# A change to a kernel

A Trainium2 kernel in raw Bass. Each change is traced through the code before it is run; then its result is given, and at the end why.

## The inputs

From the reference program:

~~~python
kernel_name = 'mk_decoder_preln_d1_seqx_r8_6a9439'
~~~

The reference program's inputs, by name, type and shape:

~~~text
x: float32 [4, 256, 128]
ctx_1024: float32 [4, 64, 128]
L0_attn_w_qkv: float32 [128, 384]
L0_attn_ln_w: float32 [128]
L0_attn_w_proj: float32 [128, 128]
L0_xattn_ln_gamma: float32 [128]
L0_xattn_ln_beta: float32 [128]
L0_xattn_w_q: float32 [128, 1024]
L0_xattn_w_kv: float32 [128, 2048]
L0_xattn_w_out: float32 [1024, 128]
L0_xattn_b_out: float32 [128]
L0_xattn_gate: float32 [1]
L0_ffn_router_w: float32 [16, 128]
L0_ffn_bias: float32 [16]
L0_ffn_gate_w: float32 [16, 128, 128]
L0_ffn_up_w: float32 [16, 128, 128]
L0_ffn_down_w: float32 [16, 128, 128]
L0_ffn_sh_gate_w: float32 [128, 256]
L0_ffn_sh_up_w: float32 [128, 256]
L0_ffn_sh_down_w: float32 [256, 128]
~~~

## The kernel

This version passes the check below. Parts that the changes do not touch are left out, as marked.

~~~python
from contextlib import ExitStack
import concourse.bass as bass
from concourse import mybir
F32 = mybir.dt.float32
F32R = mybir.dt.float32r
ALU = mybir.AluOpType
ACT = mybir.ActivationFunctionType
AX = mybir.AxisListType
P = 128
QUAD = 32
def decoder_layer(
    nc: bass.Bass,
    x_in: bass.AP,
    ctx_in: bass.AP,
    w_qkv: bass.AP,
    ln_w: bass.AP,
    w_proj: bass.AP,
    gamma: bass.AP,
    beta: bass.AP,
    w_q: bass.AP,
    w_kv: bass.AP,
    w_out: bass.AP,
# ... lines 23 to 33 left out
):
    B, T, D = x_in.shape
    NT = B * T // P
    TPB = T // P
    LS = 32
    HD = 8
    H1 = D // HD
    NR = 4
    NG = P // LS
    HR = H1 // NR
    VA = HR * (HD + 1)
    CTX = ctx_in.shape[1]
    INNER = w_q.shape[1]
    DH = 64
    H2 = INNER // DH
    NPAIR = H2 // 2
    E, _, F = gate_w.shape
    NSH = sh_gate_w.shape[1] // F
    NE = E + NSH
    NGRP = 4
    EPG = E // NGRP
    TOPK = 4
    CHUNK = 512
    NCH = B * T // CHUNK
    TPC = CHUNK // P
    LN_EPS = 1e-5
    RMS_EPS = 1e-6
    NEG = -3.0e38
    assert D == P and F == P and CTX == 64 and HR == 4 and NR * QUAD == P and LS == QUAD
    with ExitStack() as ctx:
        def sb(name, shape, dt=F32):
            return ctx.enter_context(nc.sbuf_tensor(name, shape, dt))
        def sem(name):
            return ctx.enter_context(nc.semaphore(name))
        bank = [ctx.enter_context(nc.psum_tensor(f"bank{i}", [P, 512], F32)) for i in range(4, 8)]
        wide = ctx.enter_context(nc.psum_tensor("wide", [P, 4, 512], F32))
# ... lines 70 to 115 left out
        yn = sb("yn", [P, H1, HD])
        yT = sb("yT", [P, P])
        ctxT = sb("ctxT", [P, B, CTX])
        wqT = sb("wqT", [P, NPAIR, D])
        k2 = sb("k2", [P, 2, B, 2, CTX])
        v2 = sb("v2", [P, 2, B, 2, CTX])
        qk_fold = sb("qk_fold", [P, B, NPAIR, 2 * CTX])
        vo_fold = sb("vo_fold", [P, NPAIR, B, D])
        xn2T = sb("xn2T", [P, 2, P])
        s2 = sb("s2", [P, 2, H2, CTX])
        mx2 = sb("mx2", [P, 2, H2])
        p2 = sb("p2", [P, 2, H2, CTX])
        sum2 = sb("sum2", [P, 2, H2])
        rs2 = sb("rs2", [P, 2, H2])
        p2T = sb("p2T", [P, NPAIR, P])
        xb = sb("xb", [P, 2, D])
        x3T = sb("x3T", [P, 2, P])
        x3hi = sb("x3hi", [P, NT * P], F32R)
        x3lo = sb("x3lo", [P, NT * P], F32R)
        eneg = sb("eneg", [P, NT, E])
        score = sb("score", [P, NT, E])
# ... lines 137 to 142 left out
        r_g = sb("r_g", [P, 6, NT, NGRP])
        cmp_a = sb("cmp_a", [P, NT, NGRP, NGRP])
        cmp_b = sb("cmp_b", [P, NT, NGRP, NGRP])
        lower = sb("lower", [P, NGRP, NGRP])
        top8 = sb("top8", [P, NT, 8])
        need = sb("need", [P, NT])
        wsum = sb("wsum", [P, NT])
        combine = sb("combine", [P, NT, E])
        ones_col = sb("ones_col", [P, 1])
        sil = p2[:, :, :, :].rearrange("p b h k -> p (b h k)")[:, 0:2 * CHUNK].rearrange("p (b n) -> p b n", b=2)
        act = s2[:, :, :, :].rearrange("p b h k -> p (b h k)")[:, 0:3 * CHUNK].rearrange("p (b n) -> p b n", b=3)
        x_in_s = [sem(f"x_loaded{i}") for i in range(NT)]
        wqkv_l = sem("wqkv_loaded")
        small_l = sem("small_loaded")
        row_l = sem("row_loaded")
        rw_l = sem("router_loaded")
        ctx_l = sem("ctx_loaded")
        wq_l = sem("wq_loaded")
        wkv_l = sem("wkv_loaded")
        wout_l = sem("wout_loaded")
# ... lines 163 to 196 left out
        p1_s = sem("exp1")
# ... lines 198 to 205 left out
        res1_s = sem("residual1")
# ... lines 207 to 212 left out
        p2_s = sem("exp2")
        sum2_s = sem("sum2")
        rs2_s = sem("rs2")
        pn2_s = sem("p2_normed")
        p2T_s = sem("p2_transposed")
# ... lines 218 to 220 left out
        res2_s = sem("residual2")
# ... lines 222 to 227 left out
        rwT_s = sem("rwT_copied")
        lg_s = sem("logits")
        eneg_s = sem("exp_logits")
        route = sem("route_step")
        comb_s = sem("combine_ready")
# ... lines 233 to 239 left out
        VCOL, KCOL = 2 * P, 2 * D
        OUT2 = bank[5]
        PT2 = [bank[6], bank[7]]
        order = list(range(E, NE)) + list(range(E))
        chunks = [(e, c) for e in order for c in range(NCH)]
        NK = len(chunks)
        units = [("ctx", 0), ("wq", 0), ("wq", 1)]
        for j in range(NPAIR):
            units += [("kv", j), ("A", j), ("VW", j)]
        unit_no = {u: n for n, u in enumerate(units)}
        SKEW = 2
        STEPS = NT + SKEW
        per_step = -(-len(units) // NT)
        def units_of(i):
            return units[i * per_step:(i + 1) * per_step] if i < NT else []
        block = ctx.enter_context(nc.Block())
        @block.sync
        def _(sp):
            xt = x_in.rearrange("b (n p) d -> (b n) p d", p=P)
            sp.dma_start(x[:, 0, :], xt[0]).then_inc(x_in_s[0], 16)
            sp.dma_start(wqkv_sb[:, :], w_qkv).then_inc(wqkv_l, 16)
            sp.dma_start(x[:, 1, :], xt[1]).then_inc(x_in_s[1], 16)
            sp.dma_start(ctx_sb[:, :, :], ctx_in.rearrange("(n c) s d -> (c s) n d", c=2)).then_inc(ctx_l, 16)
            sp.dma_start(lnw_col[:, :], ln_w.rearrange("(p o) -> p o", o=1)).then_inc(small_l, 16)
            sp.dma_start(gamma_col[:, :], gamma.rearrange("(p o) -> p o", o=1)).then_inc(small_l, 16)
            sp.dma_start(beta_col[:, :], beta.rearrange("(p o) -> p o", o=1)).then_inc(small_l, 16)
            sp.dma_start(row[:, 0:D], b_out.rearrange("(o d) -> o d", o=1)).then_inc(row_l, 16)
            sp.dma_start(row[:, D:D + E], router_bias.rearrange("(o d) -> o d", o=1)).then_inc(row_l, 16)
            sp.dma_start(row[:, D + E:D + E + 1], gate.rearrange("(o d) -> o d", o=1)).then_inc(row_l, 16)
            sp.dma_start(wq_sb[:, :], w_q).then_inc(wq_l, 16)
            sp.dma_start(wkv_sb[:, :], w_kv).then_inc(wkv_l, 16)
            sp.dma_start(wproj_sb[:, :], w_proj).then_inc(wproj_l, 16)
            sp.dma_start(wout_sb[:, :, :], w_out.rearrange("(j p) d -> p j d", p=P)).then_inc(wout_l, 16)
            for t in range(2, NT):
                sp.dma_start(x[:, t, :], xt[t]).then_inc(x_in_s[t], 16)
            sp.dma_start(rw_sb[:, :], router_w).then_inc(rw_l, 16)
            sp.dma_start(gu_w[:, 0, E:NE, :], sh_gate_w.rearrange("d (e f) -> d e f", f=F)).then_inc(gu_l[0], 16)
            sp.dma_start(gu_w[:, 1, E:NE, :], sh_up_w.rearrange("d (e f) -> d e f", f=F)).then_inc(gu_l[0], 16)
            for n in range(2):
                es = slice(n * E // 2, (n + 1) * E // 2)
                sp.dma_start(gu_w[:, 0, es, :], gate_w[es].rearrange("e d f -> d e f")).then_inc(gu_l[n + 1], 16)
                sp.dma_start(gu_w[:, 1, es, :], up_w[es].rearrange("e d f -> d e f")).then_inc(gu_l[n + 1], 16)
            sp.dma_start(dn_w[:, E:NE, :], sh_down_w.rearrange("(e f) d -> f e d", f=F)).then_inc(dn_l, 16)
            sp.dma_start(dn_w[:, 0:E, :], down_w.rearrange("e f d -> f e d")).then_inc(dn_l, 16)
            ot = out.rearrange("b (n p) d -> (b n) p d", p=P)
            for t in range(NT):
                sp.wait_ge(acc_s, NT * (NE - 1) + t + 1)
                sp.dma_start(ot[t], x[:, t, :]).then_inc(stored, 16)
            sp.wait_ge(stored, 16 * NT)
        @block.gpsimd
        def _(pool):
# ... lines 291 to 319 left out
            pool.partition_broadcast(rowb[:, :], row[:, :], P).then_inc(rowb_r, 1)
            def rsqrt_var(n, t, scale, eps):
                pool.wait_ge(mv_s[n], t + 1)
                pool.tensor_scalar(ve[:, n, t, :], mv[:, n, t, 1:2], scale, eps, ALU.mult, ALU.add).then_inc(ve_s[n], 1)
                pool.wait_ge(ve_s[n], t + 1)
                pool.tensor_tensor(rstd[:, n, t, :], ve[:, n, t, :], half[:, 0:1], ALU.pow).then_inc(rstd_s[n], 1)
            def rms(t):
                pool.wait_ge(ss_s, 2 * (t + 1))
                pool.tensor_scalar(ms[:, t, :], ss[:, t, :], 1.0 / D, RMS_EPS, ALU.mult, ALU.add).then_inc(ms_s, 1)
                pool.wait_ge(ms_s, t + 1)
                pool.tensor_tensor(rqk[:, t, :], ms[:, t, :], half[:, :], ALU.pow).then_inc(rqk_s, 1)
            split = [0]
            def split_weights(n):
                for e in order[split[0]:split[0] + n]:
                    part = 0 if e >= E else 1 + e // (E // 2)
                    pool.wait_ge(gu_l[part], 32)
                    pool.tensor_copy(gu_hi[:, :, e, :], gu_w[:, :, e, :]).then_inc(wsplit_hi, 1)
                    pool.wait_ge(wsplit_hi, split[0] + 1)
                    pool.tensor_tensor(gu_lo[:, :, e, :], gu_w[:, :, e, :], gu_hi[:, :, e, :].bitcast(F32),
                                       ALU.subtract).then_inc(wsplit_lo, 1)
                    split[0] += 1
            def norm_p2(t):
                pool.wait_ge(rs2_s, t + 1)
                pool.tensor_tensor(p2[:, t % 2, :, :], p2[:, t % 2, :, :],
                                   rs2[:, t % 2, :].unsqueeze(2).to_broadcast([P, H2, CTX]),
                                   ALU.mult).then_inc(pn2_s, 1)
            def add_bias(t):
                pool.wait_ge(res1_s, t + 1)
                if t >= 2:
                    pool.wait_ge(res2_s, t - 1)
                pool.tensor_tensor(xb[:, t % 2, :], x[:, t, :], bias_out[:, :], ALU.add).then_inc(xb_s, 1)
            rsqrt_var(0, 0, 1.0, LN_EPS)
            for i in range(2 * STEPS):
                if i + 1 < NT:
                    rsqrt_var(0, i + 1, 1.0, LN_EPS)
                if i < NT:
                    rms(i)
                    if i == 1:
                        pool.wait_ge(tg_r, 1)
                        pool.tensor_scalar(bias_out[:, :], rowb[:, 0:D], tgate[:, :], None, ALU.mult).then_inc(bo_r, 1)
                        pool.wait_ge(bo_r, 1)
                if 3 <= i < NT + 3:
                    split_weights(2)
                if NT + 3 <= i < 2 * NT + 3:
                    rsqrt_var(2, i - NT - 3, 1.0, LN_EPS)
                if NT <= i < 2 * NT:
                    rsqrt_var(1, i - NT, 1.0 + LN_EPS, LN_EPS * LN_EPS)
                if NT + 1 <= i < 2 * NT + 1:
                    norm_p2(i - NT - 1)
                if NT <= i < 2 * NT:
                    add_bias(i - NT)
            split_weights(NE - split[0])
        @block.scalar
        def _(sc):
            sc.wait_ge(rowb_r, 1)
            sc.activation(tgate[:, :], rowb[:, D + E:D + E + 1], ACT.Tanh).then_inc(tg_r, 1)
            def copy_xnT(t):
                sc.wait_ge(xT_s[0], t + 1)
                if t >= 2:
                    sc.wait_ge(v_s, t - 1)
                sc.copy(xnT[:, t % 2, :], T1[:, 0:P]).then_inc(xnT_s, 1)
            def squares(t):
                sc.wait_ge(qk_s, t + 1)
                for n in range(2):
                    if t >= 1:
                        sc.wait_ge(ss_s, 2 * t)
                    sc.activation(sq[:, n, :], QK[:, n * D:(n + 1) * D], ACT.Square,
                                  accum_out=ss[:, t, n:n + 1]).then_inc(ss_s, 1)
            def scale_qk(t):
                sc.wait_ge(rqk_s, t + 1)
                if t >= 2:
                    sc.wait_ge(qTp_s, t - 1)
                for n in range(2):
                    sc.activation(qkn[:, t % 2, n, :], QK[:, n * D:(n + 1) * D], ACT.Copy,
                                  scale=rqk[:, t, n:n + 1]).then_inc(qkn_s, 1)
            def copy_v(t):
                sc.wait_ge(v_s, t + 1)
                if t == 0:
                    sc.wait_ge(const_r, NG + HR)
                if t >= 3:
                    sc.wait_ge(y1_s, t - 2)
                for h in range(HR):
                    qs = slice(QUAD * h, QUAD * (h + 1))
                    sc.copy(vbd[qs, t % 3, :, :, h, 0:HD],
                            T1[qs, VCOL:VCOL + P].rearrange("p (g r d) -> p g r d", g=NG, r=NR)).then_inc(vbd_s, 1)
            def copy_qT(t):
                sc.wait_ge(qTp_s, t + 1)
                if t == 0:
                    sc.wait_ge(hm_r, 3)
                if t >= 2:
                    sc.wait_ge(S1_s, t - 1)
                sc.activation(qT[:, t % 2, :], T1[:, P:2 * P], ACT.Copy, scale=wq_col[:, :]).then_inc(qT_s, 1)
            def exp1(t):
                sc.wait_ge(sub1_s, t + 1)
                if t >= 2:
                    sc.wait_ge(p1T_s, t - 1)
                sc.activation(p1[:, t % 2, :], s1[:, t % 2, :, :].rearrange("p h k -> p (h k)"), ACT.Exp).then_inc(p1_s, 1)
            def copy_p1T(t):
                sc.wait_ge(p1T_s, t + 1)
                if t >= 1:
                    sc.wait_ge(y1_s, t)
                sc.copy(p1T[:, :, :].rearrange("p r q -> p (r q)"), PV[:, :]).then_inc(p1Tc_s, 1)
            def copy_yT(t):
                sc.wait_ge(yTp_s, t + 1)
                if t >= 1:
                    sc.wait_ge(o1_s, t)
                sc.copy(yT[:, :], PV[:, 2 * P:3 * P]).then_inc(yT_s, 1)
            def copy_fold(u):
                kind, j = u
                n = unit_no[u]
                sc.wait_ge(f_ready, n + 1)
                if kind == "ctx":
                    sc.copy(ctxT[:, :, :].rearrange("p b s -> p (b s)"), FOLD[:, 0:B * CTX]).then_inc(f_copied, 1)
                elif kind == "wq":
                    sc.activation(wqT[:, 4 * j:4 * j + 4, :].rearrange("p j d -> p (j d)"), FOLD[:, :], ACT.Copy,
                                  scale=float(DH) ** -0.5).then_inc(f_copied, 1)
                elif kind == "kv":
                    if j == 0:
                        sc.wait_ge(zeroed, 9)
                    for m, dst in enumerate((k2, v2)):
                        for h in range(2):
                            hs = slice(DH * h, DH * (h + 1))
                            last = sc.copy(dst[hs, j % 2, :, h, :],
                                           FOLD[hs, m * B * CTX:(m + 1) * B * CTX].rearrange("p (b s) -> p b s", b=B))
                    last.then_inc(f_copied, 1)
                elif kind == "A":
                    sc.copy(qk_fold[:, :, j, :], FOLD[:, :].rearrange("p (b s) -> p b s", b=B)).then_inc(f_copied, 1)
                else:
                    sc.activation(vo_fold[:, j, :, :].rearrange("p b d -> p (b d)"), FOLD[:, :], ACT.Copy,
                                  scale=tgate[:, :]).then_inc(f_copied, 1)
            def copy_xn2T(t):
                sc.wait_ge(xT_s[1], t + 1)
                if t == 0:
                    sc.wait_ge(small_l, 48)
                if t >= 2:
                    sc.wait_ge(S2_s, t - 1)
                sc.activation(xn2T[:, t % 2, :], T1[:, 0:P], ACT.Identity, scale=gamma_col[:, :],
                              bias=beta_col[:, :]).then_inc(xn2T_s, 1)
            def exp2(t):
                sc.wait_ge(sub2_s, t + 1)
                if t >= 2:
                    sc.wait_ge(p2T_s, t - 1)
                sc.activation(p2[:, t % 2, :, :].rearrange("p h k -> p (h k)"),
                              s2[:, t % 2, :, :].rearrange("p h k -> p (h k)"), ACT.Exp).then_inc(p2_s, 1)
            def copy_p2T(t):
                for n in range(2):
                    sc.wait_ge(p2T_s, t + 1)
                    if t >= 1:
                        sc.wait_ge(o2_s, t)
                    sc.copy(p2T[:, 4 * n:4 * n + 4, :].rearrange("p j q -> p (j q)"), PT2[n]).then_inc(p2Tc_s, 1)
            def copy_x3T(t):
                sc.wait_ge(xT_s[2], t + 1)
                if t >= 2:
                    sc.wait_ge(x3lo_s, t - 1)
                    sc.wait_ge(lg_s, t - 1)
                sc.copy(x3T[:, t % 2, :], T1[:, P:2 * P]).then_inc(x3T_s, 1)
                sc.wait_ge(x3T_s, t + 1)
                sc.copy(x3hi[:, t * P:(t + 1) * P], x3T[:, t % 2, :]).then_inc(x3hi_s, 1)
            def exp_logits(t):
                sc.wait_ge(lg_s, t + 1)
                sc.activation(eneg[:, t, :], T1[:, 2 * P:2 * P + E], ACT.Exp, scale=-1.0).then_inc(eneg_s, 1)
            for i in range(2 * STEPS):
                if i < NT:
                    copy_xnT(i)
                if 2 <= i < NT + 2:
                    copy_p1T(i - 2)
                if i < NT:
                    squares(i)
                if 1 <= i < NT + 1:
                    exp1(i - 1)
                for u in units_of(i)[0:1]:
                    copy_fold(u)
                if i < NT:
                    copy_v(i)
                for u in units_of(i)[1:2]:
                    copy_fold(u)
                if i < NT:
                    scale_qk(i)
                if 2 <= i < NT + 2:
                    copy_yT(i - 2)
                for u in units_of(i)[2:]:
                    copy_fold(u)
                if i < NT:
                    copy_qT(i)
                if i == NT:
                    sc.wait_ge(rwT_p, 1)
                    sc.copy(rwT[:, :], T1[:, 3 * P:3 * P + E]).then_inc(rwT_s, 1)
                if NT <= i < 2 * NT:
                    copy_xn2T(i - NT)
                if NT + 2 <= i < 2 * NT + 2:
                    copy_p2T(i - NT - 2)
                if NT + 1 <= i < 2 * NT + 1:
                    exp2(i - NT - 1)
                if NT + 3 <= i < 2 * NT + 3:
                    copy_x3T(i - NT - 3)
                    exp_logits(i - NT - 3)
            for k, (e, c) in enumerate(chunks):
                sc.wait_ge(h_s, k + 1)
                if k >= 2:
                    sc.wait_ge(g_s, k - 1)
                sc.activation(sil[:, k % 2, :], bank[k % 2], ACT.Silu).then_inc(sil_s, 1)
        @block.vector
        def _(dve):
            def norm_stats(n, t):
                dve.bn_stats(stats[:, n, t % 2, :], x[:, t, :]).then_inc(bn_s[n], 1)
                dve.wait_ge(bn_s[n], t + 1)
                dve.bn_aggr(mv[:, n, t, :], stats[:, n, t % 2, :]).then_inc(mv_s[n], 1)
            def norm_apply(n, t):
                dve.wait_ge(rstd_s[n], t + 1)
                if t >= 2:
                    dve.wait_ge(xT_s[n], t - 1)
                dve.tensor_scalar(xn[:, n, t % 2, :], x[:, t, :], mv[:, n, t, 0:1], rstd[:, n, t, :],
                                  ALU.subtract, ALU.mult).then_inc(xn_s[n], 1)
            def build_kbd(t):
                dve.wait_ge(kTp_s, t + 1)
                if t >= 2:
                    dve.wait_ge(S1_s, t - 1)
                dve.tensor_tensor(kbd[:, t % 2, :, :, :],
                                  QK[:, KCOL:KCOL + P].rearrange("p (g k) -> p g k", g=NG).unsqueeze(2)
                                  .to_broadcast([P, NG, HR, LS]),
                                  hmask[:, :].unsqueeze(1).unsqueeze(3).to_broadcast([P, NG, HR, LS]),
                                  ALU.mult).then_inc(kbd_s, 1)
            def softmax1(t):
                s = s1[:, t % 2, :, :]
                dve.wait_ge(S1_s, t + 1)
                if t == 0:
                    dve.wait_ge(const_r, NG)
                if t >= 2:
                    dve.wait_ge(p1_s, t - 1)
                dve.tensor_tensor(s.rearrange("p (r h) k -> p r h k", r=NR),
                                  wide[:, :, 0:P].rearrange("p r (h k) -> p r h k", h=HR),
                                  causal[:, :].unsqueeze(1).unsqueeze(1).to_broadcast([P, NR, HR, LS]),
                                  ALU.add).then_inc(sm1_s, 1)
                dve.wait_ge(sm1_s, t + 1)
                dve.tensor_reduce(mx1[:, t % 2, :], s, AX.X, ALU.max).then_inc(mx1_s, 1)
                dve.wait_ge(mx1_s, t + 1)
                dve.tensor_tensor(s, s, mx1[:, t % 2, :].unsqueeze(2).to_broadcast([P, H1, LS]),
                                  ALU.subtract).then_inc(sub1_s, 1)
            def norm_y(t):
                y = PV[:, 0:NR * VA].rearrange("p (h d) -> p h d", d=HD + 1)
                dve.wait_ge(y1_s, t + 1)
                if t >= 1:
                    dve.wait_ge(yn_s, t)
                dve.reciprocal(rs1[:, :], y[:, :, HD]).then_inc(rs1_s, 1)
                dve.wait_ge(rs1_s, t + 1)
                if t >= 1:
                    dve.wait_ge(yTp_s, t)
                dve.tensor_tensor(yn[:, :, :], y[:, :, 0:HD], rs1[:, :].unsqueeze(2).to_broadcast([P, H1, HD]),
                                  ALU.mult).then_inc(yn_s, 1)
            def residual1(t):
                dve.wait_ge(o1_s, t + 1)
                dve.tensor_tensor(x[:, t, :], PV[:, 3 * P:4 * P], x[:, t, :], ALU.add).then_inc(res1_s, 1)
            def softmax2_max(t):
                s = wide[:, 2 * (t % 2):2 * (t % 2) + 2, :].rearrange("p b (h k) -> p (b h) k", k=CTX)
                dve.wait_ge(S2_s, t + 1)
                if t >= 2:
                    dve.wait_ge(sub2_s, t - 1)
                dve.tensor_reduce(mx2[:, t % 2, :], s, AX.X, ALU.max).then_inc(mx2_s, 1)
                dve.wait_ge(mx2_s, t + 1)
                if t >= 2:
                    dve.wait_ge(p2_s, t - 1)
                dve.tensor_tensor(s2[:, t % 2, :, :], s, mx2[:, t % 2, :].unsqueeze(2).to_broadcast([P, H2, CTX]),
                                  ALU.subtract).then_inc(sub2_s, 1)
            def softmax2_sum(t):
                dve.wait_ge(p2_s, t + 1)
                dve.tensor_reduce(sum2[:, t % 2, :], p2[:, t % 2, :, :], AX.X, ALU.add).then_inc(sum2_s, 1)
                dve.wait_ge(sum2_s, t + 1)
                if t >= 2:
                    dve.wait_ge(pn2_s, t - 1)
                dve.reciprocal(rs2[:, t % 2, :], sum2[:, t % 2, :]).then_inc(rs2_s, 1)
            def residual2(t):
                dve.wait_ge(o2_s, t + 1)
                dve.wait_ge(xb_s, t + 1)
                dve.wait_ge(xn_s[1], t + 1)
                dve.tensor_tensor(x[:, t, :], OUT2[:, 0:D], xb[:, t % 2, :], ALU.add).then_inc(res2_s, 1)
            def split_x3(t):
                dve.wait_ge(x3hi_s, t + 1)
                dve.tensor_tensor(x3lo[:, t * P:(t + 1) * P], x3T[:, t % 2, :],
                                  x3hi[:, t * P:(t + 1) * P].bitcast(F32), ALU.subtract).then_inc(x3lo_s, 1)
            dve.wait_ge(x_in_s[0], 16)
            norm_stats(0, 0)
            for i in range(2 * STEPS):
                if i + 1 < NT:
                    dve.wait_ge(x_in_s[i + 1], 16)
                    norm_stats(0, i + 1)
                if i < NT:
                    norm_apply(0, i)
                if i == 0:
                    dve.wait_ge(headsel_r, 2)
                    dve.tensor_reduce(hmask[:, :], headsel[:, :].rearrange("p (r h) -> p h r", r=NR), AX.X,
                                      ALU.add).then_inc(hm_r, 1)
                    dve.wait_ge(hm_r, 1)
                    dve.wait_ge(small_l, 48)
                    dve.tensor_scalar(hmask[:, :], hmask[:, :], lnw_col[:, :], None, ALU.mult).then_inc(hm_r, 1)
                    dve.tensor_scalar(wq_col[:, :], lnw_col[:, :], float(HD) ** -0.5, None, ALU.mult).then_inc(hm_r, 1)
                    dve.wait_ge(hm_r, 3)
                if NT <= i < 2 * NT:
                    norm_apply(1, i - NT)
                if NT + 3 <= i < 2 * NT + 3:
                    norm_apply(2, i - NT - 3)
                if 1 <= i < NT + 1:
                    softmax1(i - 1)
                if 2 <= i < NT + 2:
                    norm_y(i - 2)
                if i < NT:
                    build_kbd(i)
                if 2 <= i < NT + 2:
                    residual1(i - 2)
                if NT - 1 <= i < 2 * NT - 1:
                    dve.wait_ge(res1_s, i - NT + 2)
                    norm_stats(1, i - NT + 1)
                if NT + 1 <= i < 2 * NT + 1:
                    softmax2_max(i - NT - 1)
                    softmax2_sum(i - NT - 1)
                if NT + 3 <= i < 2 * NT + 3:
                    split_x3(i - NT - 3)
                if NT + 2 <= i < 2 * NT + 2:
                    residual2(i - NT - 2)
                    dve.wait_ge(res2_s, i - NT - 2 + 1)
                    norm_stats(2, i - NT - 2)
            step = [0]
            def then(ins):
                step[0] += 1
                ins.then_inc(route, 1)
                dve.wait_ge(route, step[0])
            def routing():
                ev, gv = [P, NT, E], [P, NT, NGRP]
                dve.wait_ge(eneg_s, NT)
                then(dve.tensor_scalar(r_a[:, :, :], eneg[:, :, :], 1.0, None, ALU.add))
                then(dve.reciprocal(score[:, :, :], r_a[:, :, :]))
                then(dve.tensor_tensor(biased[:, :, :], score[:, :, :],
                                       rowb[:, D:D + E].unsqueeze(1).to_broadcast(ev), ALU.add))
                quad = biased[:, :, :].rearrange("p t (g a b) -> p t g a b", g=NGRP, a=2)
                v_hi = r_p[:, :, :, :]
# ... lines 654 to 663 left out
                then(dve.tensor_tensor(lmax, lmax, gmin, ALU.max))
                then(dve.tensor_tensor(gs, gmax, lmax, ALU.add))
                gg = [P, NT, NGRP, NGRP]
                other = gs.unsqueeze(2).to_broadcast(gg)
                own = gs.unsqueeze(3).to_broadcast(gg)
                then(dve.tensor_tensor(cmp_a[:, :, :, :], other, own, ALU.is_equal))
# ... lines 670 to 710 left out
            def multiply(k):
                dve.wait_ge(sil_s, k + 1)
                dve.wait_ge(u_s, k + 1)
                if k >= 3:
                    dve.wait_ge(y_s, k - 2)
                dve.tensor_tensor(act[:, k % 3, :], sil[:, k % 2, :], bank[2 + k % 2], ALU.mult).then_inc(g_s, 1)
            def accumulate(k):
                e, c = chunks[k]
                dve.wait_ge(y_s, k + 1)
                if k >= NCH:
                    dve.wait_ge(acc_s, TPC * (k - NCH + 1))
                for n in range(TPC):
                    t = c * TPC + n
                    w = combine[:, t, e:e + 1] if e < E else ones_col[:, :]
                    dve.scalar_tensor_tensor(out=x[:, t, :], in0=bank[4 + k % 2][:, n * D:(n + 1) * D], scalar=w,
                                             in1=x[:, t, :], op0=ALU.mult, op1=ALU.add).then_inc(acc_s, 1)
            routing()
            for k in range(NK + 2):
# ... lines 729 to 733 left out
        def _(pe):
            def transpose_xn(n, t, dst):
                pe.wait_ge(xn_s[n], t + 1)
                pe.transpose(dst, xn[:, n, t % 2, :], ident[:, :]).then_inc(xT_s[n], 1)
            def project_qkv(t):
                pe.wait_ge(xnT_s, t + 1)
                if t == 0:
                    pe.wait_ge(wqkv_l, 16)
                if t >= 1:
                    pe.wait_ge(kbd_s, t)
                pe.matmul(QK[:, 0:2 * D], xnT[:, t % 2, :], wqkv_sb[:, 0:2 * D], start=True, stop=True).then_inc(qk_s, 1)
            def project_v(t):
                for h in range(HR):
                    wv = wqkv_sb[:, 2 * D:3 * D].rearrange("p (r h d) -> p r h d", r=NR, h=HR)[:, :, h, :]
                    for g in range(NG):
                        last = pe.matmul(T1[QUAD * h:QUAD * (h + 1), VCOL + QUAD * g:VCOL + QUAD * (g + 1)],
                                         xnT[:, t % 2, LS * g:LS * (g + 1)], wv, start=True, stop=True)
                last.then_inc(v_s, 1)
            def transpose_qk(t):
                pe.wait_ge(qkn_s, 2 * (t + 1))
                pe.transpose(QK[:, KCOL:KCOL + P], qkn[:, t % 2, 1, :], ident[:, :]).then_inc(kTp_s, 1)
                pe.wait_ge(vbd_s, HR * (t + 1))
                pe.transpose(T1[:, P:2 * P], qkn[:, t % 2, 0, :], ident[:, :]).then_inc(qTp_s, 1)
            def scores1(t):
                pe.wait_ge(qT_s, t + 1)
                pe.wait_ge(kbd_s, t + 1)
                if t >= 1:
                    pe.wait_ge(sm1_s, t)
                for g in range(NG):
                    for r in range(NR):
                        rows = slice(QUAD * r, QUAD * (r + 1))
                        last = pe.matmul(wide[QUAD * g:QUAD * (g + 1), r, 0:P], qT[rows, t % 2, LS * g:LS * (g + 1)],
                                         kbd[rows, t % 2, g, :, :].rearrange("p h k -> p (h k)"), start=True, stop=True)
                last.then_inc(S1_s, 1)
            def transpose_p1(t):
                pe.wait_ge(p1_s, t + 1)
                if t >= 1:
                    pe.wait_ge(res1_s, t)
                for r in range(NR):
                    last = pe.transpose(PV[:, r * P:(r + 1) * P], p1[:, t % 2, r * P:(r + 1) * P], ident[:, :])
                last.then_inc(p1T_s, 1)
            def values1(t):
                pe.wait_ge(p1Tc_s, t + 1)
                pe.wait_ge(vbd_s, HR * (t + 1))
                for r in range(NR):
                    for g in range(NG):
                        last = pe.matmul(PV[QUAD * g:QUAD * (g + 1), r * VA:(r + 1) * VA],
                                         p1T[:, r, LS * g:LS * (g + 1)],
                                         vbd[:, t % 3, g, r, :, :].rearrange("p h d -> p (h d)"), start=True, stop=True)
                last.then_inc(y1_s, 1)
            def project_y(t):
                pe.wait_ge(yn_s, t + 1)
                pe.transpose(PV[:, 2 * P:3 * P], yn[:, :, :].rearrange("p h d -> p (h d)"), ident[:, :]).then_inc(yTp_s, 1)
            def project_out(t):
                if t == 0:
                    pe.wait_ge(wproj_l, 16)
                pe.wait_ge(yT_s, t + 1)
                pe.matmul(PV[:, 3 * P:4 * P], yT[:, :], wproj_sb[:, :], start=True, stop=True).then_inc(o1_s, 1)
            def fold(u):
                kind, j = u
                n = unit_no[u]
                if n >= 1:
                    pe.wait_ge(f_copied, n)
                if kind == "ctx":
                    pe.wait_ge(ctx_l, 16)
                    for m in range(2):
                        last = pe.transpose(FOLD[:, m * P:(m + 1) * P], ctx_sb[:, m, :], ident[:, :])
                elif kind == "wq":
                    pe.wait_ge(wq_l, 16)
                    for m in range(4):
                        last = pe.transpose(FOLD[:, m * P:(m + 1) * P], wq_sb[:, (4 * j + m) * P:(4 * j + m + 1) * P],
                                            ident[:, :])
                elif kind == "kv":
                    pe.wait_ge(wkv_l, 16)
                    for m in range(2):
                        last = pe.matmul(FOLD[:, m * B * CTX:(m + 1) * B * CTX],
                                         wkv_sb[:, m * INNER + j * P:m * INNER + (j + 1) * P],
                                         ctxT[:, :, :].rearrange("p b s -> p (b s)"), start=True, stop=True)
                elif kind == "A":
                    last = pe.matmul(FOLD[:, :], wqT[:, j, :], k2[:, j % 2, :, :, :].rearrange("p b h s -> p (b h s)"),
                                     start=True, stop=True)
                else:
                    pe.wait_ge(wout_l, 16)
                    for b in range(B):
                        last = pe.matmul(FOLD[:, b * D:(b + 1) * D], v2[:, j % 2, b, :, :].rearrange("p h s -> p (h s)"),
                                         wout_sb[:, j, :], start=True, stop=True)
                last.then_inc(f_ready, 1)
            def scores2(t):
                b = t // TPB
                pe.wait_ge(xn2T_s, t + 1)
                if t == 0:
                    pe.wait_ge(sm1_s, NT)
                    pe.wait_ge(f_copied, len(units))
                if t >= 2:
                    pe.wait_ge(sub2_s, t - 1)
                fold_b = qk_fold[:, b, :, :].rearrange("p j s -> p (j s)")
                for n in range(2):
                    last = pe.matmul(wide[:, 2 * (t % 2) + n, :], xn2T[:, t % 2, :], fold_b[:, n * 512:(n + 1) * 512],
                                     start=True, stop=True)
                last.then_inc(S2_s, 1)
            def transpose_p2(t):
                pe.wait_ge(pn2_s, t + 1)
                if t == 0:
                    pe.wait_ge(res1_s, NT)
                if t >= 1:
                    pe.wait_ge(p2Tc_s, 2 * t)
                for j in range(NPAIR):
                    last = pe.transpose(PT2[j // 4][:, (j % 4) * P:(j % 4 + 1) * P], p2[:, t % 2, 2 * j:2 * j + 2, :].rearrange("p h k -> p (h k)"),
                                        ident[:, :])
                last.then_inc(p2T_s, 1)
            def output2(t):
                b = t // TPB
                pe.wait_ge(p2Tc_s, 2 * (t + 1))
                if t >= 1:
                    pe.wait_ge(res2_s, t)
                for j in range(NPAIR):
                    last = pe.matmul(OUT2[:, 0:D], p2T[:, j, :], vo_fold[:, j, b, :], start=(j == 0), stop=(j == NPAIR - 1))
                last.then_inc(o2_s, 1)
            def logits(t):
                pe.wait_ge(x3T_s, t + 1)
                pe.matmul(T1[:, 2 * P:2 * P + E], x3T[:, t % 2, :], rwT[:, :], start=True, stop=True).then_inc(lg_s, 1)
            pe.wait_ge(ident_r, 1)
            for i in range(2 * STEPS):
                us = units_of(i)
                if i < NT:
                    if i >= 1:
                        pe.wait_ge(qT_s, i)
                    transpose_xn(0, i, T1[:, 0:P])
                if 2 <= i < NT + 2:
                    transpose_p1(i - 2)
                if i < NT:
                    project_qkv(i)
                    project_v(i)
                for u in us[0:1]:
                    fold(u)
                if 1 <= i < NT + 1:
                    scores1(i - 1)
                if 2 <= i < NT + 2:
                    values1(i - 2)
                for u in us[1:2]:
                    fold(u)
                if i < NT:
                    transpose_qk(i)
                if 2 <= i < NT + 2:
                    project_y(i - 2)
                for u in us[2:]:
                    fold(u)
                if 2 <= i < NT + 2:
                    project_out(i - 2)
                if i == NT:
                    pe.wait_ge(qT_s, NT)
                    pe.wait_ge(rw_l, 16)
                    pe.transpose(T1[:, 3 * P:3 * P + E], rw_sb[:, :], ident[0:E, 0:E]).then_inc(rwT_p, 1)
                    pe.wait_ge(rwT_s, 1)
                if NT <= i < 2 * NT:
                    if i - NT - 4 >= 0:
                        pe.wait_ge(eneg_s, i - NT - 4 + 1)
                    if i > NT:
                        pe.wait_ge(xn2T_s, i - NT)
                    transpose_xn(1, i - NT, T1[:, 0:P])
                if NT + 2 <= i < 2 * NT + 2:
                    transpose_p2(i - NT - 2)
                if NT <= i < 2 * NT:
                    scores2(i - NT)
                if NT + 2 <= i < 2 * NT + 2:
                    output2(i - NT - 2)
                if NT + 3 <= i < 2 * NT + 3:
                    t = i - NT - 3
                    pe.wait_ge(xn2T_s, min(i - NT + 1, NT))
                    if t >= 1:
                        pe.wait_ge(eneg_s, t)
                    transpose_xn(2, t, T1[:, P:2 * P])
                    logits(t)
            def gate_up(k):
                e, c = chunks[k]
                pe.wait_ge(wsplit_lo, order.index(e) + 1)
                pe.wait_ge(wsplit_hi, order.index(e) + 1)
                pe.wait_ge(x3lo_s, TPC * (c + 1))
                if k == 0:
                    pe.wait_ge(sub2_s, NT)
                if k >= 2:
                    pe.wait_ge(g_s, k - 1)
                cols = slice(c * CHUNK, (c + 1) * CHUNK)
                for m, (dst, done) in enumerate(((bank[k % 2], h_s), (bank[2 + k % 2], u_s))):
                    pe.matmul(dst, gu_lo[:, m, e, :], x3hi[:, cols], start=True, stop=False)
                    pe.matmul(dst, gu_hi[:, m, e, :], x3lo[:, cols], start=False, stop=False)
                    pe.matmul(dst, gu_hi[:, m, e, :], x3hi[:, cols], start=False, stop=True).then_inc(done, 1)
            def down(k):
                e, c = chunks[k]
                pe.wait_ge(g_s, k + 1)
                if k == 0:
                    pe.wait_ge(dn_l, 32)
                    pe.wait_ge(eneg_s, NT)
                    pe.wait_ge(res2_s, NT)
                if k >= 2:
                    pe.wait_ge(acc_s, TPC * (k - 1))
                for n in range(TPC):
                    last = pe.matmul(bank[4 + k % 2][:, n * D:(n + 1) * D], act[:, k % 3, n * P:(n + 1) * P],
                                     dn_w[:, e, :], start=True, stop=True)
                last.then_inc(y_s, 1)
            for k in range(NK + 2):
                if k < NK:
# ... lines 936 to 938 left out
_INS = ["x", "ctx_1024", "L0_attn_w_qkv", "L0_attn_ln_w", "L0_attn_w_proj", "L0_xattn_ln_gamma", "L0_xattn_ln_beta",
# ... lines 940 to 942 left out
def kernel(**inputs):
# ... lines 944 to 949 left out
    for name in _INS:
        a = _np.ascontiguousarray(inputs[name])
        arrays[f"in_{name}_dram"] = a
        args.append(nc.dram_tensor(f"in_{name}_dram", a.shape, _mybir.dt.from_np(a.dtype), kind="ExternalInput").ap())
    out = nc.dram_tensor("out_dram", inputs["x"].shape, F32, kind="ExternalOutput").ap()
# ... lines 955 to 958 left out
~~~

## The check

Each version is built for the chip and then run in the instruction-level simulator with its race detector on. The run must end, and the outputs must be finite and agree with the reference within bounds. A version can fail by a data race, a semaphore race, a deadlock, NaN or inf, wrong values, a read of memory that it has not written, or a refusal by the build. The simulator fills memory that was never written with NaN and refuses most reads of bytes that still belong to an earlier tile.

## Change 1, to the kernel above

~~~diff
--- before.py
+++ after.py
@@ -122,9 +122,9 @@
         qk_fold = sb("qk_fold", [P, B, NPAIR, 2 * CTX])
         vo_fold = sb("vo_fold", [P, NPAIR, B, D])
         xn2T = sb("xn2T", [P, 2, P])
-        s2 = sb("s2", [P, 2, H2, CTX])
+        s2 = sb("s2", [P, H2, CTX])
         mx2 = sb("mx2", [P, 2, H2])
-        p2 = sb("p2", [P, 2, H2, CTX])
+        p2 = sb("p2", [P, 3, H2, CTX])
         sum2 = sb("sum2", [P, 2, H2])
         rs2 = sb("rs2", [P, 2, H2])
         p2T = sb("p2T", [P, NPAIR, P])
@@ -149,8 +149,9 @@
         wsum = sb("wsum", [P, NT])
         combine = sb("combine", [P, NT, E])
         ones_col = sb("ones_col", [P, 1])
-        sil = p2[:, :, :, :].rearrange("p b h k -> p (b h k)")[:, 0:2 * CHUNK].rearrange("p (b n) -> p b n", b=2)
-        act = s2[:, :, :, :].rearrange("p b h k -> p (b h k)")[:, 0:3 * CHUNK].rearrange("p (b n) -> p b n", b=3)
+        spare = p2[:, :, :, :].rearrange("p b h k -> p (b h k)")
+        sil = spare[:, 0:2 * CHUNK].rearrange("p (b n) -> p b n", b=2)
+        act = spare[:, 2 * CHUNK:5 * CHUNK].rearrange("p (b n) -> p b n", b=3)
         x_in_s = [sem(f"x_loaded{i}") for i in range(NT)]
         wqkv_l = sem("wqkv_loaded")
         small_l = sem("small_loaded")
@@ -248,7 +249,7 @@
             units += [("kv", j), ("A", j), ("VW", j)]
         unit_no = {u: n for n, u in enumerate(units)}
         SKEW = 2
-        STEPS = NT + SKEW
+        STEPS = NT + SKEW + 1
         per_step = -(-len(units) // NT)
         def units_of(i):
             return units[i * per_step:(i + 1) * per_step] if i < NT else []
@@ -340,7 +341,7 @@
                     split[0] += 1
             def norm_p2(t):
                 pool.wait_ge(rs2_s, t + 1)
-                pool.tensor_tensor(p2[:, t % 2, :, :], p2[:, t % 2, :, :],
+                pool.tensor_tensor(p2[:, t % 3, :, :], p2[:, t % 3, :, :],
                                    rs2[:, t % 2, :].unsqueeze(2).to_broadcast([P, H2, CTX]),
                                    ALU.mult).then_inc(pn2_s, 1)
             def add_bias(t):
@@ -350,24 +351,24 @@
                 pool.tensor_tensor(xb[:, t % 2, :], x[:, t, :], bias_out[:, :], ALU.add).then_inc(xb_s, 1)
             rsqrt_var(0, 0, 1.0, LN_EPS)
             for i in range(2 * STEPS):
+                if i < NT:
+                    rms(i)
                 if i + 1 < NT:
                     rsqrt_var(0, i + 1, 1.0, LN_EPS)
-                if i < NT:
-                    rms(i)
                     if i == 1:
                         pool.wait_ge(tg_r, 1)
                         pool.tensor_scalar(bias_out[:, :], rowb[:, 0:D], tgate[:, :], None, ALU.mult).then_inc(bo_r, 1)
                         pool.wait_ge(bo_r, 1)
                 if 3 <= i < NT + 3:
                     split_weights(2)
-                if NT + 3 <= i < 2 * NT + 3:
-                    rsqrt_var(2, i - NT - 3, 1.0, LN_EPS)
+                if NT + 4 <= i < 2 * NT + 4:
+                    rsqrt_var(2, i - NT - 4, 1.0, LN_EPS)
                 if NT <= i < 2 * NT:
                     rsqrt_var(1, i - NT, 1.0 + LN_EPS, LN_EPS * LN_EPS)
-                if NT + 1 <= i < 2 * NT + 1:
-                    norm_p2(i - NT - 1)
-                if NT <= i < 2 * NT:
-                    add_bias(i - NT)
+                if NT + 2 <= i < 2 * NT + 2:
+                    norm_p2(i - NT - 2)
+                if NT + 2 <= i < 2 * NT + 2:
+                    add_bias(i - NT - 2)
             split_weights(NE - split[0])
         @block.scalar
         def _(sc):
@@ -457,10 +458,10 @@
                               bias=beta_col[:, :]).then_inc(xn2T_s, 1)
             def exp2(t):
                 sc.wait_ge(sub2_s, t + 1)
-                if t >= 2:
-                    sc.wait_ge(p2T_s, t - 1)
-                sc.activation(p2[:, t % 2, :, :].rearrange("p h k -> p (h k)"),
-                              s2[:, t % 2, :, :].rearrange("p h k -> p (h k)"), ACT.Exp).then_inc(p2_s, 1)
+                if t >= 3:
+                    sc.wait_ge(p2T_s, t - 2)
+                sc.activation(p2[:, t % 3, :, :].rearrange("p h k -> p (h k)"),
+                              s2[:, :, :].rearrange("p h k -> p (h k)"), ACT.Exp).then_inc(p2_s, 1)
             def copy_p2T(t):
                 for n in range(2):
                     sc.wait_ge(p2T_s, t + 1)
@@ -479,40 +480,42 @@
                 sc.wait_ge(lg_s, t + 1)
                 sc.activation(eneg[:, t, :], T1[:, 2 * P:2 * P + E], ACT.Exp, scale=-1.0).then_inc(eneg_s, 1)
             for i in range(2 * STEPS):
+                us = units_of(i)
                 if i < NT:
                     copy_xnT(i)
                 if 2 <= i < NT + 2:
                     copy_p1T(i - 2)
                 if i < NT:
                     squares(i)
-                if 1 <= i < NT + 1:
-                    exp1(i - 1)
-                for u in units_of(i)[0:1]:
+                for u in us[0:1]:
                     copy_fold(u)
                 if i < NT:
                     copy_v(i)
-                for u in units_of(i)[1:2]:
-                    copy_fold(u)
-                if i < NT:
                     scale_qk(i)
-                if 2 <= i < NT + 2:
-                    copy_yT(i - 2)
-                for u in units_of(i)[2:]:
+                for u in us[1:2]:
                     copy_fold(u)
                 if i < NT:
                     copy_qT(i)
+                if 2 <= i < NT + 2:
+                    copy_yT(i - 2)
+                for u in us[2:3]:
+                    copy_fold(u)
+                if 1 <= i < NT + 1:
+                    exp1(i - 1)
+                for u in us[3:]:
+                    copy_fold(u)
                 if i == NT:
                     sc.wait_ge(rwT_p, 1)
                     sc.copy(rwT[:, :], T1[:, 3 * P:3 * P + E]).then_inc(rwT_s, 1)
                 if NT <= i < 2 * NT:
                     copy_xn2T(i - NT)
-                if NT + 2 <= i < 2 * NT + 2:
-                    copy_p2T(i - NT - 2)
+                if NT + 4 <= i < 2 * NT + 4:
+                    copy_x3T(i - NT - 4)
+                    exp_logits(i - NT - 4)
+                if NT + 3 <= i < 2 * NT + 3:
+                    copy_p2T(i - NT - 3)
                 if NT + 1 <= i < 2 * NT + 1:
                     exp2(i - NT - 1)
-                if NT + 3 <= i < 2 * NT + 3:
-                    copy_x3T(i - NT - 3)
-                    exp_logits(i - NT - 3)
             for k, (e, c) in enumerate(chunks):
                 sc.wait_ge(h_s, k + 1)
                 if k >= 2:
@@ -576,13 +579,13 @@
                     dve.wait_ge(sub2_s, t - 1)
                 dve.tensor_reduce(mx2[:, t % 2, :], s, AX.X, ALU.max).then_inc(mx2_s, 1)
                 dve.wait_ge(mx2_s, t + 1)
-                if t >= 2:
-                    dve.wait_ge(p2_s, t - 1)
-                dve.tensor_tensor(s2[:, t % 2, :, :], s, mx2[:, t % 2, :].unsqueeze(2).to_broadcast([P, H2, CTX]),
+                if t >= 1:
+                    dve.wait_ge(p2_s, t)
+                dve.tensor_tensor(s2[:, :, :], s, mx2[:, t % 2, :].unsqueeze(2).to_broadcast([P, H2, CTX]),
                                   ALU.subtract).then_inc(sub2_s, 1)
             def softmax2_sum(t):
                 dve.wait_ge(p2_s, t + 1)
-                dve.tensor_reduce(sum2[:, t % 2, :], p2[:, t % 2, :, :], AX.X, ALU.add).then_inc(sum2_s, 1)
+                dve.tensor_reduce(sum2[:, t % 2, :], p2[:, t % 3, :, :], AX.X, ALU.add).then_inc(sum2_s, 1)
                 dve.wait_ge(sum2_s, t + 1)
                 if t >= 2:
                     dve.wait_ge(pn2_s, t - 1)
@@ -599,9 +602,6 @@
             dve.wait_ge(x_in_s[0], 16)
             norm_stats(0, 0)
             for i in range(2 * STEPS):
-                if i + 1 < NT:
-                    dve.wait_ge(x_in_s[i + 1], 16)
-                    norm_stats(0, i + 1)
                 if i < NT:
                     norm_apply(0, i)
                 if i == 0:
@@ -613,30 +613,34 @@
                     dve.tensor_scalar(hmask[:, :], hmask[:, :], lnw_col[:, :], None, ALU.mult).then_inc(hm_r, 1)
                     dve.tensor_scalar(wq_col[:, :], lnw_col[:, :], float(HD) ** -0.5, None, ALU.mult).then_inc(hm_r, 1)
                     dve.wait_ge(hm_r, 3)
+                if 2 <= i < NT + 2:
+                    norm_y(i - 2)
+                if 1 <= i < NT + 1:
+                    softmax1(i - 1)
+                if i < NT:
+                    build_kbd(i)
+                if i + 1 < NT:
+                    dve.wait_ge(x_in_s[i + 1], 16)
+                    norm_stats(0, i + 1)
+                if 2 <= i < NT + 2:
+                    residual1(i - 2)
                 if NT <= i < 2 * NT:
                     norm_apply(1, i - NT)
-                if NT + 3 <= i < 2 * NT + 3:
-                    norm_apply(2, i - NT - 3)
-                if 1 <= i < NT + 1:
-                    softmax1(i - 1)
-                if 2 <= i < NT + 2:
-                    norm_y(i - 2)
-                if i < NT:
-                    build_kbd(i)
-                if 2 <= i < NT + 2:
-                    residual1(i - 2)
                 if NT - 1 <= i < 2 * NT - 1:
                     dve.wait_ge(res1_s, i - NT + 2)
                     norm_stats(1, i - NT + 1)
+                if NT + 4 <= i < 2 * NT + 4:
+                    norm_apply(2, i - NT - 4)
                 if NT + 1 <= i < 2 * NT + 1:
                     softmax2_max(i - NT - 1)
-                    softmax2_sum(i - NT - 1)
+                if NT + 2 <= i < 2 * NT + 2:
+                    softmax2_sum(i - NT - 2)
+                if NT + 4 <= i < 2 * NT + 4:
+                    split_x3(i - NT - 4)
                 if NT + 3 <= i < 2 * NT + 3:
-                    split_x3(i - NT - 3)
-                if NT + 2 <= i < 2 * NT + 2:
-                    residual2(i - NT - 2)
-                    dve.wait_ge(res2_s, i - NT - 2 + 1)
-                    norm_stats(2, i - NT - 2)
+                    residual2(i - NT - 3)
+                    dve.wait_ge(res2_s, i - NT - 3 + 1)
+                    norm_stats(2, i - NT - 3)
             step = [0]
             def then(ins):
                 step[0] += 1
@@ -838,7 +842,7 @@
                 if t >= 1:
                     pe.wait_ge(p2Tc_s, 2 * t)
                 for j in range(NPAIR):
-                    last = pe.transpose(PT2[j // 4][:, (j % 4) * P:(j % 4 + 1) * P], p2[:, t % 2, 2 * j:2 * j + 2, :].rearrange("p h k -> p (h k)"),
+                    last = pe.transpose(PT2[j // 4][:, (j % 4) * P:(j % 4 + 1) * P], p2[:, t % 3, 2 * j:2 * j + 2, :].rearrange("p h k -> p (h k)"),
                                         ident[:, :])
                 last.then_inc(p2T_s, 1)
             def output2(t):
@@ -866,44 +870,47 @@
                     project_v(i)
                 for u in us[0:1]:
                     fold(u)
+                if 2 <= i < NT + 2:
+                    values1(i - 2)
                 if 1 <= i < NT + 1:
                     scores1(i - 1)
-                if 2 <= i < NT + 2:
-                    values1(i - 2)
                 for u in us[1:2]:
                     fold(u)
                 if i < NT:
                     transpose_qk(i)
                 if 2 <= i < NT + 2:
                     project_y(i - 2)
-                for u in us[2:]:
+                for u in us[2:3]:
                     fold(u)
                 if 2 <= i < NT + 2:
                     project_out(i - 2)
+                for u in us[3:]:
+                    fold(u)
                 if i == NT:
                     pe.wait_ge(qT_s, NT)
                     pe.wait_ge(rw_l, 16)
                     pe.transpose(T1[:, 3 * P:3 * P + E], rw_sb[:, :], ident[0:E, 0:E]).then_inc(rwT_p, 1)
                     pe.wait_ge(rwT_s, 1)
                 if NT <= i < 2 * NT:
-                    if i - NT - 4 >= 0:
-                        pe.wait_ge(eneg_s, i - NT - 4 + 1)
+                    if i - NT - 5 >= 0:
+                        pe.wait_ge(eneg_s, i - NT - 5 + 1)
                     if i > NT:
                         pe.wait_ge(xn2T_s, i - NT)
                     transpose_xn(1, i - NT, T1[:, 0:P])
-                if NT + 2 <= i < 2 * NT + 2:
-                    transpose_p2(i - NT - 2)
+                if NT + 3 <= i < 2 * NT + 3:
+                    transpose_p2(i - NT - 3)
                 if NT <= i < 2 * NT:
                     scores2(i - NT)
-                if NT + 2 <= i < 2 * NT + 2:
-                    output2(i - NT - 2)
-                if NT + 3 <= i < 2 * NT + 3:
-                    t = i - NT - 3
+                if NT + 4 <= i < 2 * NT + 4:
+                    t = i - NT - 4
                     pe.wait_ge(xn2T_s, min(i - NT + 1, NT))
                     if t >= 1:
                         pe.wait_ge(eneg_s, t)
                     transpose_xn(2, t, T1[:, P:2 * P])
-                    logits(t)
+                if NT + 3 <= i < 2 * NT + 3:
+                    output2(i - NT - 3)
+                if NT + 4 <= i < 2 * NT + 4:
+                    logits(i - NT - 4)
             def gate_up(k):
                 e, c = chunks[k]
                 pe.wait_ge(wsplit_lo, order.index(e) + 1)
~~~

### Trace

**Step 1. The diff, hunk by hunk.**
- Buffers: `s2` loses its slot axis and `p2` goes from 2 to 3 slots. `sil` and `act` both become views of `p2` through `spare`.
- `STEPS` grows by one, so each engine loop has `2 * (NT + 3)` trips.
- Pool: `norm_p2` uses `t % 3`. `rms(i)` goes before `rsqrt_var(0, i + 1)`, and the `i == 1` bias block nests under `i + 1 < NT`. `rsqrt_var(2)` starts at NT+4, `norm_p2` and `add_bias` at NT+2.
- Scalar: `exp2` uses `t % 3` and waits `p2T_s >= t - 2`. The first-phase order changes (`scale_qk`, `copy_yT`, `exp1`, folds). In the second phase `copy_x3T`/`exp_logits` start at NT+4 and stand ahead of `copy_p2T` (NT+3), with `exp2` last.
- Vector: single `s2`, with wait `p2_s >= t`. `norm_stats(0)`, `norm_y` and `norm_apply(1)` move. `softmax2_sum` starts at NT+2, `residual2` at NT+3, `norm_apply(2)` and `split_x3` at NT+4.
- Tensor: `transpose_p2` reads `t % 3`. `values1` goes before `scores1`, and the folds split in four. `transpose_p2`/`output2` start at NT+3 and `transpose_xn(2)`/`logits` at NT+4, with `output2` between those two.

**Step 2. Shapes.** `FOLD[:, :]` is 512 wide and split by `B` into `2 * CTX = 128`, so B = 4. Two banks viewed as `(h k)` with k = 64 give H2 = 16 and NPAIR = 8. There are 3 + 24 = 27 units. The `us[3:]` slice suits NT = 8 and `per_step = 4`, but it holds for any NT. `p2` has 3 × 1024 = 3072 elements per partition and `act` ends at 5 × 512 = 2560, so it is in bounds. Total space: 2048 + 2048 before, 1024 + 3072 after, which is equal.

**Step 3. Does `act` in `p2` race with the last attention reads?** `multiply(0)` writes elements 1024 to 1535, which is slot 1. It waits `sil_s >= 1`. The Scalar engine reaches that activation only after `copy_p2T(NT - 1)` has waited `p2T_s >= NT`, so every transpose of `p2` is complete. The Pool rewrite precedes those transposes through `pn2_s`. Ordered.

**Step 4. Single `s2`.** `softmax2_max(t)` overwrites `s2` after `p2_s >= t`, meaning `exp2(t - 1)` has read it. `exp2(t)` waits `sub2_s >= t + 1`. For the slots of `p2`, `exp2(3)` writes slot 0 after `p2T_s >= 1`, meaning tile 0 is transposed. The single `s2` and the three-slot `p2` both hold.

**Step 5. First phase, trip i, for a cycle.**
- PE: `values1(i-2)` needs `copy_p1T(i-2)`, early in the Scalar trip. `scores1(i-1)` needs `qT_s >= i` from the trip before.
- Vector: `norm_y(i-2)` needs `values1(i-2)`, and `softmax1(i-1)` needs `scores1(i-1)`; PE issues them in that same order.
- `build_kbd(i)` needs `transpose_qk(i)`, which needs `scale_qk(i)`, which needs `rms(i)`, which needs `squares(i)`. None of these needs `norm_stats(0, i+1)`, now behind `build_kbd`.
- Folds: PE unit us[1] needs us[0] copied, and Scalar copies it before `copy_v`. us[2] needs us[1], copied before `copy_qT`. us[3] needs us[2], copied before `exp1`.

No cycle shows in the first phase. The bias block at i = 1 still runs, since 2 < NT.

**Step 6. Trip NT.** PE waits `rwT_s`, and Scalar reaches that copy after `exp1(NT-1)`, fed by `softmax1(NT-1)`, which Vector issues before `norm_apply(1, 0)`. `norm_apply(1, 0)` needs `rsqrt_var(1, 0)`, from stats taken in trip NT-1. `copy_xn2T(0)` then releases `scores2(0)`. This trip passes.

**Step 7. Trips NT+1 to NT+3.**
- NT+1: `softmax2_max(0)`, then `exp2(0)` makes `p2_s` 1.
- NT+2: `softmax2_max(1)` waits `p2_s >= 1`, then `softmax2_sum(0)`. Pool runs `norm_p2(0)` and `add_bias(0)`. Scalar runs `exp2(1)`.
- NT+3: PE runs `transpose_p2(0)`, `scores2(3)`, then `output2(0)`, which waits `p2Tc_s >= 2`. Scalar has no x3 work yet, since NT + 4 <= i is false. It runs `copy_p2T(0)`, so `p2Tc_s` becomes 2, and then `exp2(2)`. Vector runs `residual2(0)` and `norm_stats(2, 0)`.

**Step 8. Trip NT+4, the first with both parts.** PE order is:
`transpose_xn(1, 4, ...)`, `transpose_p2(1)`, `scores2(4)`, `transpose_xn(2, 0, ...)`, then `output2(i - NT - 3)` = `output2(1)`, then `logits(i - NT - 4)` = `logits(0)`.

Scalar order is:
`copy_xn2T(4)`, `copy_x3T(0)`, `exp_logits(0)`, `copy_p2T(1)`, `exp2(3)`.

Can both queues proceed? `transpose_p2(1)` waits `pn2_s >= 2` and `p2Tc_s >= 2`, both reachable. `transpose_xn(2, 0)` waits `xn_s[2] >= 1`, reachable through `norm_apply(2, 0)`. Scalar then finishes `copy_x3T(0)`.

Next, PE stands at `pe.wait_ge(p2Tc_s, 2 * (t + 1))` with t = 1, needing 4. The semaphore holds 2. Its only printed increments are in `copy_p2T`, two per tile, so the missing two come from `copy_p2T(1)`.

Scalar stands at `sc.wait_ge(lg_s, t + 1)` with t = 0, needing 1. `lg_s` is incremented only in `logits`, and `logits(0)` is behind `output2(1)` in the PE program. `copy_p2T(1)` is behind `exp_logits(0)` in the Scalar program.

**Step 9. Could either wait be passed?** A wait holds the later instructions of its own engine, so neither queue can skip ahead. The Trainium skill states that ScalarE queues are strict FIFO and that TensorE reorders only weight loads while matmuls stay in program order. No early increment exists: after trip NT+3 the counts are `p2Tc_s` = 2 and `lg_s` = 0. The old code had both engines put the p2T work first (`copy_p2T` before `copy_x3T`, `output2` before `logits`), so this cycle is new.

**Step 10. Remaining engines.** Vector `residual2(1)` in trip NT+4 waits `o2_s >= 2` and stops too. Pool stops in a later trip. Neither feeds `p2Tc_s` or `lg_s` independently. The bodies of `routing` and `kernel` are partly left out, but the cycle lies before routing.

**Step 11. Weighing.** The buffer changes close by their waits, and no earlier fault was found in the first phase. The cycle `output2(1)` → `copy_p2T(1)` → `exp_logits(0)` → `logits(0)` → `output2(1)` is independent of timing and met on every schedule. The forecast is a hang in trip NT+4, before any output is stored.

Verdict before the run: it deadlocks (chance of passing: 2 in 100).

### Result

The version deadlocked.

~~~text
DeadlockException: Deadlock detected!
simulate(): machine quiescent with 11 timeline(s) still parked — deadlock:
  Core 0: PE waits for ACT, ACT waits for PE.
  Core 0: PE is stuck at I-2604 (EventSemaphore, just before kernel.py:854): p2T_copied (Sem185) is 2 and must be >= 4. ACT I-729 (TensorCopy, kernel.py:470) would add 1, but comes 2 instructions after I-726, where ACT is stuck; 13 more instructions would add to it.
  Core 0: ACT is stuck at I-726 (Activation, kernel.py:481): logits (Sem196) is 0 and must be >= 1. PE I-2614 (Matmult, kernel.py:858) would add 1, but comes 9 instructions after I-2604, where PE is stuck; 7 more instructions would add to it.
  Core 0: DVE is stuck at I-1240 (EventSemaphore, just before kernel.py:597): out2 (Sem186) is 1 and must be >= 2. PE I-2612 (Matmult, kernel.py:854) would add 1, but comes 8 instructions after I-2604, where PE is stuck; 6 more instructions would add to it.
  Core 0: SP is stuck at I-82 (DMACopy, kernel.py:288): accumulated (Sem205) is 0 and must be >= 137. DVE I-1492 (TensorScalarPtr,
~~~

## Trying a fix

Step 8 found this cycle. PE stands in `output2(1)`, where `p2T_copied` is 2 and needs 4. ACT stands in `exp_logits(0)`, where `logits` is 0 and needs 1. Moving `exp_logits` behind `copy_p2T` breaks it and keeps PE's new order. The message is cut after the SP line.

~~~diff
--- before.py
+++ after.py
@@ -512,7 +512,8 @@
                 if NT + 4 <= i < 2 * NT + 4:
                     copy_x3T(i - NT - 4)
-                    exp_logits(i - NT - 4)
                 if NT + 3 <= i < 2 * NT + 3:
                     copy_p2T(i - NT - 3)
+                if NT + 4 <= i < 2 * NT + 4:
+                    exp_logits(i - NT - 4)
                 if NT + 1 <= i < 2 * NT + 1:
                     exp2(i - NT - 1)
~~~

`copy_x3T(0)` and `copy_p2T(1)` now need only transposes that PE issues before `output2(1)`. That lets `output2(1)` and `logits(0)` run, and then `exp_logits(0)`. Later trips repeat this, and the last x3 trip has no `copy_p2T`. PE's `eneg_s` waits still guard `T1`, and no count or space changes. A race hidden by the early stop, in the reordered phases or the shared `p2` views, is the remaining risk; the printed waits appear to cover it. Chance of passing: 90 in 100.

The patched version passed the check.

The run confirms that the cycle is gone and that no further fault showed in the simulator; the patched version was not run on a chip. The patch cures the fault. It gives up `exp_logits` ahead of `copy_p2T`; PE could instead issue `logits` before `output2`, which was not run. The forecast's "need only transposes" is false: `copy_p2T(1)` also waits `o2_s >= 1`, which the matmuls of `output2(0)` supply. The message as printed breaks off inside the SP line, not after it.

## Why change 1 failed

The deciding rule comes from the code and the message: an unmet wait holds everything later on its engine, so two queues must not each keep the other's missing increment behind a wait. Before the change both engines put the p2T work ahead of the logits work. The Trainium skill's introduction to debugging hangs lists an unsatisfiable set of semaphore waits as a cause of kernel hangs, so a chip would hang too (not run).

The trace in hindsight. Steps 8 and 9 decided it, and both hold: the first lined up both queues in trip NT+4, and the second closed the escape, since neither queue can pass its wait. Step 10's claim that `residual2(1)` stops at `o2_s >= 2` matches the message, which gives out2 as 1. Its claim that Pool stops later fits the code: `rsqrt_var(2, 1)` needs `norm_stats(2, 1)`, behind `residual2(1)`. Step 2's mention of NT = 8 fits the message: the required 137 equals `NT * (NE - 1) + t + 1` with NT = 8, NE = 18, t = 0. The buffer conclusions of steps 3 and 4 are borne out in the simulator by the patched version, which keeps them.

To carry over. When a pipeline change moves stages of different tiles within one trip, write the order of each engine involved, starting with the first trip in which all the moved stages are active. Check that no waits on two or more engines form a cycle in which each needs an increment queued behind the next.
